# A change to a kernel

A Trainium2 kernel in raw Bass. Each change is traced through the code before it is run; then its result is given, and at the end why.

## The inputs

From the reference program:

~~~python
kernel_name = 'mk_macaron_d1_jaxref_r8_f1ea65'
~~~

The reference program's inputs, by name, type and shape:

~~~text
L0_attn_x: float32 [16, 512, 128]
L0_attn_w_q: float32 [128, 1024]
L0_attn_w_k: float32 [128, 1024]
L0_attn_w_v: float32 [128, 1024]
L0_attn_w_proj: float32 [1024, 128]
L0_attn_b_proj: float32 [128]
L0_attn_ln_gamma: float32 [128]
L0_attn_ln_beta: float32 [128]
L0_ffn_w_gate: float32 [352, 128]
L0_ffn_w_up: float32 [352, 128]
L0_ffn_w_down: float32 [128, 352]
~~~

## The kernel

This version passes the check below. Parts that the changes do not touch are left out, as marked.

~~~python
from contextlib import ExitStack
import concourse.bass as bass
from concourse import mybir
F32 = mybir.dt.float32
F32R = mybir.dt.float32r
ALU = mybir.AluOpType
ACT = mybir.ActivationFunctionType
AX = mybir.AxisListType
B, S, D = 16, 512, 128
NH, HD = 16, 64
PAIRS = NH // 2
NP = B * PAIRS
FF = 352
T = S // 128
# ... lines 15 to 26 left out
    def sb(self, name, shape, dt=F32):
        return self.ctx.enter_context(self.nc.sbuf_tensor(name, shape, dt))
    def ps(self, name, shape):
        return self.ctx.enter_context(self.nc.psum_tensor(name, shape, F32))
    def sem(self, name):
        return self.ctx.enter_context(self.nc.semaphore(name))
# ... lines 33 to 36 left out
def there(n, count):
    return not isinstance(n, int) or 0 <= n < count
def wait(eng, sem, count):
    if not isinstance(count, int) or count > 0:
        eng.wait_ge(sem, count)
class FirstLayer:
# ... lines 43 to 47 left out
    turn_h, down, add = (10, 12, 14, 15), 16, 17
    mom, scale, apply, turn_xm, xf, y0, beta = 18, 19, 20, 21, 22, 22, 32
class LastLayer:
    lead = -1
    mom, scale, apply, gamma = 14, 16, 17, 18
# ... lines 53 to 56 left out
    turn_h, down, add = (49, 50, 51, 52), 54, 55
def batch_at(layer, slot, b, t):
    c = b + layer.lead - slot // 32
    return [c] if slot % 32 == t and 0 <= c < B else []
# ... lines 61 to 64 left out
def half(n):
    return slice(64 * n, 64 * n + 64)
def tiles(ap):
    return ap.rearrange("p (t d) -> p t d", t=T)
def each_tile(ap):
    return ap[:, :].rearrange("p (o d) -> p o d", o=1).broadcast_to([128, T, D])
class Norm:
# ... lines 72 to 85 left out
    def moments(self, nc, dve, c, src):
        v = nc.vector
        for t in range(T):
            ins = v.bn_stats(self.stats[:, t, :], src[:, t * D:(t + 1) * D])
        ins.then_inc(self.s_stats, 1)
        dve.wait_ge(self.s_stats, c + 1)
        v.scalar_tensor_tensor(self.mean[:, :], self.stats[:, :, 1], -1.0, self.stats[:, :, 4], ALU.mult, ALU.subtract)
        for t in range(T):
            ins = v.bn_aggr(self.mv[:, t, :], self.stats[:, t, :])
        ins.then_inc(self.s_mom, 1)
        dve.wait_ge(self.s_mom, c + 1)
        v.tensor_scalar(self.mean[:, :], self.mean[:, :], 0.5, None, ALU.mult)
        v.tensor_scalar(self.var[:, :], self.mv[:, :, 1], self.eps, None, ALU.add).then_inc(self.s_var, 1)
    def scales(self, nc, pool, neg_half, c):
        g = nc.gpsimd
        pool.wait_ge(self.s_var, c + 1)
        g.tensor_tensor(self.rstd[:, :], self.var[:, :], neg_half[:, 0:T], ALU.pow).then_inc(self.s_rstd, 1)
        pool.wait_ge(self.s_rstd, c + 1)
        g.tensor_tensor(self.off[:, :], self.mean[:, :], self.rstd[:, :], ALU.mult).then_inc(self.s_off, 1)
    def apply(self, nc, act, c, dst, src):
        act.wait_ge(self.s_off, c + 1)
        for t in range(T):
            ins = nc.scalar.activation(dst[:, t * D:(t + 1) * D], src[:, t * D:(t + 1) * D], ACT.Identity,
                                       scale=self.rstd[:, t:t + 1], bias=self.off[:, t:t + 1])
        ins.then_inc(self.s_out, 1)
class Quant:
    def __init__(self, mem, name, n):
        self.amax, self.scale, self.tie, self.inv = (
            mem.sb(f"{name}_{k}", [128, n]) for k in ("amax", "scale", "tie", "inv"))
# ... lines 115 to 122 left out
    def maxima(self, nc, dve, c, val, b):
# ... lines 124 to 127 left out
        v.tensor_scalar(self.scale[:, b], self.amax[:, b], -SIXTH, -1e-12, ALU.mult, ALU.min).then_inc(self.s_scales, 1)
        dve.wait_ge(self.s_scales, c + 1)
        v.reciprocal(self.inv[:, b], self.tie[:, b]).then_inc(self.s_inv, 1)
    def divide(self, nc, pool, c, val, b):
        pool.wait_ge(self.s_inv, c + 1)
        nc.gpsimd.tensor_tensor(blocks(val), blocks(val), per_block(self.inv[:, b], b.stop - b.start),
                                ALU.mult).then_inc(self.s_scaled, 1)
    def magics(self, nc, act, c, magic, val):
        act.wait_ge(self.s_scaled, c + 1)
        nc.scalar.activation(magic, val, ACT.Abs, scale=STEPS).then_inc(self.s_magic, 1)
    def round(self, nc, dve, c, magic, val):
        dve.wait_ge(self.s_magic, c + 1)
        nc.vector.scalar_tensor_tensor(val, magic, LEAST, val, ALU.max, ALU.add).then_inc(self.s_added, 1)
        dve.wait_ge(self.s_added, c + 1)
        nc.vector.scalar_tensor_tensor(val, magic, LEAST, val, ALU.max, ALU.subtract).then_inc(self.s_grid, 1)
    def rescale(self, nc, pool, c, val, b):
        pool.wait_ge(self.s_grid, c + 1)
        nc.gpsimd.tensor_tensor(blocks(val), blocks(val), per_block(self.scale[:, b], b.stop - b.start),
                                ALU.mult).then_inc(self.s_quant, 1)
class Ffn:
# ... lines 148 to 154 stand in the diff
        self.hqT = mem.sb(f"{name}hqT", [128, FT, S])
        self.pF = mem.ps(f"{name}pF", [128, S])
        self.qx = Quant(mem, f"{name}qx", T * XB)
        self.qh = Quant(mem, f"{name}qh", T * HB)
        self.s_xqT_ps = mem.sem(f"{name}s_xqT_ps")
        self.s_xqT = mem.sem(f"{name}s_xqT")
# ... lines 161 to 178 left out
    def pe_turn(self, dst, src):
        return self.nc.tensor.transpose(dst, src, self.ident[:, :])
    def pe_x(self, pe, c):
        pe.wait_ge(self.qx.s_quant, c + 1)
        for t in range(T):
            ins = self.pe_turn(self.pF[:, t * D:(t + 1) * D], self.xn[:, t * D:(t + 1) * D])
        ins.then_inc(self.s_xqT_ps, 1)
    def pe_gate(self, pe, c, k):
# ... lines 187 to 190 left out
        for n in range(2):
            ins = self.nc.tensor.matmul(self.bank(c, k)[half(n), 0:FF], self.xqT[:, k * 128 + 64 * n:k * 128 + 64 * n + 64],
                                        self.wguT[:, 0, 0:FF], start=True, stop=True)
        ins.then_inc(self.s_gate, 1)
    def pe_up(self, pe, c, k):
# ... lines 196 to 201 left out
        for n in range(2):
            ins = self.nc.tensor.matmul(self.bank(c, k)[half(n), 0:FF], self.xqT[:, k * 128 + 64 * n:k * 128 + 64 * n + 64],
                                        self.wguT[:, 1, 0:FF], start=True, stop=True)
        ins.then_inc(self.s_up, 1)
    def pe_h(self, pe, c, k):
# ... lines 207 to 212 left out
        row = self.row(k)
        for ch in range(FT):
            f0 = min(ch * 128, FF - 128)
            ins = self.nc.tensor.transpose(self.pF[:, ch * 128:(ch + 1) * 128], row[:, f0:f0 + 128], self.ident[:, :])
        ins.then_inc(self.s_hT_ps, 1)
    def pe_down(self, pe, c):
        pe.wait_ge(self.s_hT, 4 * c + 4)
        for t in range(T):
            for ch in range(FT):
                for n in range(2):
                    ins = self.nc.tensor.matmul(self.pF[half(n), t * D:(t + 1) * D],
                                                self.hqT[:, ch, t * 128 + 64 * n:t * 128 + 64 * n + 64],
                                                self.wdT[:, ch, :], start=ch == 0, stop=ch == FT - 1)
        ins.then_inc(self.s_down, 1)
    def act_x(self, act, c):
        act.wait_ge(self.s_xqT_ps, c + 1)
        self.nc.scalar.activation(self.xqT[:, :], self.pF[:, :], ACT.Copy).then_inc(self.s_xqT, 1)
    def act_tanh(self, act, c, k):
        act.wait_ge(self.s_gate, 4 * c + k + 1)
        self.nc.scalar.activation(self.row(k), self.bank(c, k)[:, 0:FF], ACT.Tanh, scale=0.5).then_inc(self.s_tanh, 1)
    def act_h(self, act, c, k):
        act.wait_ge(self.s_hT_ps, 4 * c + k + 1)
        self.nc.scalar.activation(self.hqT[:, :, k * 128:(k + 1) * 128],
                                  self.pF[:, 0:FP].rearrange("p (c k) -> p c k", c=FT), ACT.Copy).then_inc(self.s_hT, 1)
# ... lines 237 to 240 left out
    def dve_silu(self, dve, c, k):
        dve.wait_ge(self.s_tanh, 4 * c + k + 1)
        self.nc.vector.scalar_tensor_tensor(self.row(k), self.row(k), 1.0, self.bank(c, k)[:, 0:FF],
                                            ALU.add, ALU.mult).then_inc(self.s_silu, 1)
    def dve_h(self, dve, c, k):
        dve.wait_ge(self.s_up, 4 * c + k + 1)
        self.nc.vector.scalar_tensor_tensor(self.row(k), self.row(k), 0.5, self.bank(c, k)[:, 0:FF],
                                            ALU.mult, ALU.mult).then_inc(self.s_h, 1)
# ... lines 249 to 265 left out
def make_program(nc, x_in, w_q, w_k, w_v, w_proj, b_proj, gamma_in, beta_in, w_gate, w_up, w_down, out):
    v, a, g, pe_ = nc.vector, nc.scalar, nc.gpsimd, nc.tensor
    x_g = x_in.rearrange("b (t p) d -> b p t d", p=128)
    out_g = out.rearrange("b (t p) d -> b p t d", p=128)
    KT = S // 128
    GP = 4
    ROUNDS = KT * (NP // GP)
    SCALE = float(HD) ** -0.5
    NW = FT * FP
    def steps(eng, body):
# ... lines 276 to 290 stand in the diff
        neg_half = m.sb("neg_half", [128, T])
        gamma = m.sb("gamma", [128, D])
        beta = m.sb("beta", [128, D])
# ... lines 294 to 300 stand in the diff
        sel = m.sb("sel", [128, 2, 128], F32R)
        xin = m.sb("xin", [128, T * D])
# ... lines 303 to 318 stand in the diff
        REC = m.sb("REC", [128, 4, 4])
        RC = m.sb("RC", [128, 2, 4, 4], F32R)
        RROW = m.sb("RROW", [128, S], F32R)
        nmax = [m.sb(f"nmax{i}", [128, 2, KT], F32R) for i in range(2)]
        pS = m.ps("pS", [128, 2, S])
        pX = m.ps("pX", [128, 2, S])
        pO = m.ps("pO", [128, S])
        pM = m.ps("pM", [128, S])
        F = Ffn(nc, m, "F", ident, wguT, wdT, 0)
        L = Ffn(nc, m, "L", ident, wguT, wdT, 1)
        F.spare, F.alone = (F.pF, pO, pM, pS[:, 0, :]), 0
        L.spare, L.alone = (L.pF, pO, pM, pS[:, 0, :]), B - 1
        norm_x = Norm(m, "nx", 1e-5)
        norm_x1 = Norm(m, "nx1", 1e-5)
        norm_y = Norm(m, "ny", 1e-6)
        norm_x2 = Norm(m, "nx2", 1e-5)
        s_ident = m.sem("s_ident")
        s_const = m.sem("s_const")
# ... lines 337 to 342 stand in the diff
        s_one = m.sem("s_one")
        s_zero = m.sem("s_zero")
        s_ones = m.sem("s_ones")
        s_x = m.sem("s_x")
        s_x1 = m.sem("s_x1")
# ... lines 348 to 360 stand in the diff
        s_va = m.sem("s_va")
        s_qlo = m.sem("s_qlo")
        s_klo = m.sem("s_klo")
        s_xs = m.sem("s_xs")
        s_max = m.sem("s_max")
        s_sh = m.sem("s_sh")
# ... lines 367 to 370 left out
        s_ot = m.sem("s_ot")
        s_l = m.sem("s_l")
        s_lrow = m.sem("s_lrow")
        s_lc = m.sem("s_lc")
        s_rec = m.sem("s_rec")
        s_rhi = m.sem("s_rhi")
        s_rlo = m.sem("s_rlo")
        s_rrow = m.sem("s_rrow")
        s_rb = m.sem("s_rb")
# ... lines 380 to 385 stand in the diff
                wraw = L.h[:, 0:NW].rearrange("p (k f) -> p k f", k=3)
                sp.dma_start(tiles(xin[:, :]), x_g[0]).then_inc(s_x, 16)
                sp.wait_ge(s_pad, 1)
                for k, w in enumerate((w_gate, w_up)):
                    sp.dma_start(wraw[:, k, 0:256].rearrange("p (t d) -> p t d", t=2),
                                 w[0:256, :].rearrange("(t p) d -> p t d", p=128)).then_inc(s_wraw, 16)
# ... lines 392 to 399 stand in the diff
                sp.wait_ge(s_ones, 5)
                def body(b, p, bpar):
                    i = PAIRS * b + p
                    new = 1 - p % 2
                    if p % 2 == 1 and there(i - 2, NP):
                        sp.wait_ge(s_rlo, i // 2)
                        for j in range(4):
                            for hl in range(2):
                                r = 4 * hl + j
                                sp.dma_start(RROW[r:r + 1, :].bitcast(F32), RC[:, hl, j, :].bitcast(F32)).then_inc(s_rrow, 16)
                    if there(i + 1, NP):
                        sp.wait_ge(s_max, 4 * (i + 2))
                        for hd in range(2):
                            sp.dma_start(SH[new][64 * hd:64 * hd + 1, :].bitcast(F32),
                                         nmax[new][:, hd, :].bitcast(F32)).then_inc(s_sh, 16)
                    if p == 4 and there(b + 2, B) and there(b + 1, B):
                        sp.wait_ge(s_x1, b + 2)
                        sp.dma_start(tiles(xin[:, :]), x_g[b + 2]).then_inc(s_x, 16)
                    if p == 6 and there(b - 2, B):
                        sp.wait_ge(s_res, b - 1)
                        sp.dma_start(out_g[b - 2], tiles(X2[b % 2][:, :])).then_inc(s_out, 16)
                    if p % 2 == 0 and there(i - 1, NP):
                        sp.wait_ge(s_lrow, i // 2)
                        for j in range(4):
                            sp.dma_start(LC[:, j, :], LROW[32 * j:32 * j + 1, :]).then_inc(s_lc, 16)
                steps(sp, body)
                sp.wait_ge(s_out, 16 * B)
            @block.gpsimd
            def _(pool):
                g.memset(L.h[:, 0:NW], 0.0).then_inc(s_pad, 1)
# ... lines 430 to 434 left out
                g.memset(ones[:, :], 1.0).then_inc(s_one, 1)
                pool.wait_ge(s_one, 1)
# ... lines 437 to 442 left out
                def first_ffn(b, t):
                    for c, k in parts_at(FirstLayer, FirstLayer.divide_h, b, t):
                        F.pool_divide_h(pool, c, k)
                    for c, k in parts_at(FirstLayer, FirstLayer.rescale_h, b, t):
                        F.pool_rescale_h(pool, c, k)
                    for c in batch_at(FirstLayer, FirstLayer.scale, b, t):
                        norm_x1.scales(nc, pool, neg_half, c)
# ... lines 450 to 456 stand in the diff
                                        ALU.add).then_inc(s_x1b, 1)
                    for c in batch_at(FirstLayer, FirstLayer.scale_x, b, t):
                        if c > 0:
                            norm_x.scales(nc, pool, neg_half, c)
                    for c in batch_at(FirstLayer, FirstLayer.divide_x, b, t):
                        if c > 0:
# ... lines 463 to 466 left out
                def last_ffn(b, t):
                    for c, k in parts_at(LastLayer, LastLayer.divide_h, b, t):
                        L.pool_divide_h(pool, c, k)
                    for c, k in parts_at(LastLayer, LastLayer.rescale_h, b, t):
                        L.pool_rescale_h(pool, c, k)
                    for c in batch_at(LastLayer, LastLayer.scale, b, t):
                        norm_y.scales(nc, pool, neg_half, c)
# ... lines 474 to 483 stand in the diff
                        L.pool_divide_x(pool, c)
                    for c in batch_at(LastLayer, LastLayer.rescale_x, b, t):
                        L.pool_rescale_x(pool, c)
                def body(b, p, bpar):
                    i = PAIRS * b + p
                    par = p % 2
                    for s in range(KT):
                        if s == 0 and p % 2 == 1 and there(i - 2, NP):
                            pool.wait_ge(s_rec, i // 2)
                            wait(pool, s_rrow, 128 * (i // 2 - 1))
                            g.tensor_tensor(RC[:, 0, :, :], REC[:, :, :],
                                            ones[:, 0:16].rearrange("p (h t) -> p h t", h=4), ALU.mult).then_inc(s_rhi, 1)
                            pool.wait_ge(s_rhi, i // 2)
                            g.tensor_tensor(RC[:, 1, :, :], REC[:, :, :], RC[:, 0, :, :].bitcast(F32),
                                            ALU.subtract).then_inc(s_rlo, 1)
                        first_ffn(b, 4 * p + s)
                        last_ffn(b, 4 * p + s)
                        if s == 1 and there(i, NP):
                            pool.wait_ge(s_exp, 4 * i + 2)
                            wait(pool, s_l, (i - 3) // 2 + 1)
                            for hd in range(2):
                                ins = g.tensor_tensor(ES[i % 3][:, hd, :], E[0][:, hd, :], E[1][:, hd, :], ALU.add)
                            ins.then_inc(s_add, 1)
                        if s > 1 and there(i, NP):
                            pool.wait_ge(s_exp, 4 * i + s + 1)
                            pool.wait_ge(s_add, 3 * i + s - 1)
                            for hd in range(2):
                                ins = g.tensor_tensor(ES[i % 3][:, hd, :], ES[i % 3][:, hd, :], E[s][:, hd, :], ALU.add)
                            ins.then_inc(s_add, 1)
                steps(pool, body)
            @block.scalar
            def _(act):
# ... lines 516 to 518 left out
                for k in range(3):
                    act.wait_ge(s_wT_ps, k + 1)
                    src = (pO, pM, pX[:, 0, :])[k]
                    dst = wguT[:, k, :] if k < 2 else wdT[:, :, :].rearrange("p t d -> p (t d)")
                    a.activation(dst, src[:, 0:FP], ACT.Copy, scale=1.0 if k < 2 else 0.5).then_inc(s_wT, 1)
                def first_ffn_psum(b, t):
                    for c in batch_at(FirstLayer, FirstLayer.turn_x + 1, b, t):
                        F.act_x(act, c)
                    for c, k in parts_behind(FirstLayer, FirstLayer.gate, b, t):
                        F.act_tanh(act, c, k)
                    for c, k in parts_behind(FirstLayer, FirstLayer.turn_h, b, t):
# ... lines 530 to 536 stand in the diff
                    for c, k in parts_behind(LastLayer, LastLayer.gate, b, t):
                        L.act_tanh(act, c, k)
                    for c, k in parts_behind(LastLayer, LastLayer.turn_h, b, t):
                        L.act_h(act, c, k)
# ... lines 541 to 549 stand in the diff
                    for c in batch_at(FirstLayer, FirstLayer.magic_x, b, t):
                        if c > 0:
                            F.act_magic_x(act, c)
                def last_ffn(b, t):
# ... lines 554 to 560 stand in the diff
                        L.act_magic_x(act, c)
                def body(b, p, bpar):
                    i = PAIRS * b + p
                    for s in range(KT):
                        t = 4 * p + s
                        first_ffn_psum(b, t)
                        last_ffn_psum(b, t)
                        if there(i, NP):
                            act.wait_ge(s_scores, 4 * i + s + 1)
                            wait(act, s_pv, 4 * i - 3 + s)
                            wait(act, s_add, 3 * i - 2 + max(s - 1, 0))
# ... lines 572 to 591 stand in the diff
                        last_ffn(b, t)
                steps(act, body)
            @block.vector
            def _(dve):
                for i in range(2):
                    v.memset(SH[i][:, :].bitcast(F32), 0.0)
                v.memset(RROW[:, :].bitcast(F32), 0.0)
                v.memset(onesr[:, :].bitcast(F32), 1.0).then_inc(s_ones, 1)
# ... lines 600 to 602 left out
                for j in range(2):
                    for hd in range(2):
                        r = 2 * j + hd
                        v.tensor_tensor(sel[0:8, j, half(hd)], ident[0:8, r:r + 1].broadcast_to([8, 64]),
                                        ident[0:8, 4 + r:5 + r].broadcast_to([8, 64]), ALU.add).then_inc(s_ones, 1)
# ... lines 608 to 615 left out
                def maxima(x, px, t):
                    if there(x, NP):
                        dve.wait_ge(s_xs, 4 * x + t + 1)
                        if t == 0:
                            wait(dve, s_sh, 32 * (x - 1))
                        v.tensor_reduce(nmax[px % 2][:, :, t:t + 1], pX[:, :, :], AX.X, ALU.max,
                                        negate=True).then_inc(s_max, 1)
                def first_ffn_psum(b, t):
# ... lines 624 to 627 left out
                    for c in batch_at(FirstLayer, FirstLayer.add, b, t):
                        dve.wait_ge(F.s_down, c + 1)
                        v.tensor_tensor(X1[c % 3][:, :], F.pF[:, :], xin[:, :], ALU.add).then_inc(s_x1, 1)
                def last_ffn_psum(b, t):
                    for c, k in parts_behind(LastLayer, LastLayer.gate, b, t):
                        L.dve_silu(dve, c, k)
                    for c, k in parts_behind(LastLayer, LastLayer.up, b, t):
                        L.dve_h(dve, c, k)
                    for c in batch_at(LastLayer, LastLayer.add, b, t):
# ... lines 637 to 642 stand in the diff
                        F.dve_round_h(dve, c, k)
                    for c in batch_at(FirstLayer, FirstLayer.mom, b, t):
                        dve.wait_ge(s_x1, c + 1)
                        norm_x1.moments(nc, dve, c, X1[c % 3])
                    for c in batch_at(FirstLayer, FirstLayer.mom_x, b, t):
# ... lines 648 to 657 left out
                def last_ffn(b, t):
                    for c, k in parts_at(LastLayer, LastLayer.max_h, b, t):
                        L.dve_max_h(dve, c, k)
                    for c, k in parts_at(LastLayer, LastLayer.round_h, b, t):
                        L.dve_round_h(dve, c, k)
                    for c in batch_at(LastLayer, LastLayer.mom, b, t):
                        dve.wait_ge(s_yacc, PAIRS // 2 * (c + 1))
                        norm_y.moments(nc, dve, c, Yacc[c % 2])
# ... lines 666 to 676 stand in the diff
                    for c in batch_at(LastLayer, LastLayer.max_x, b, t):
                        dve.wait_ge(norm_x2.s_out, c + 1)
                        L.dve_max_x(dve, c)
                    for c in batch_at(LastLayer, LastLayer.round_x, b, t):
                        L.dve_round_x(dve, c)
                def body(b, p, bpar):
                    i = PAIRS * b + p
                    par = p % 2
                    for s in range(KT):
                        t = 4 * p + s
                        if s == 0 and p % 2 == 1 and there(i - 2, NP):
                            dve.wait_ge(s_lc, 64 * (i // 2))
                            v.reciprocal(REC[:, :, :], LC[:, :, :]).then_inc(s_rec, 1)
# ... lines 690 to 709 stand in the diff
                            dve.wait_ge(s_proj, (i - 3) // 2)
                            dve.wait_ge(s_y0, bo + 1)
                            wait(dve, s_yacc, (i - 5) // 2)
                            v.tensor_tensor(Yacc[yp][:, :], pX[:, 0, :], Yacc[yp][:, :], ALU.add).then_inc(s_yacc, 1)
                        first_ffn(b, t)
# ... lines 715 to 717 left out
            def _(pe):
                pe.wait_ge(s_ident, 3)
                pe.wait_ge(L.qh.s_quant, 1)
                for k in range(3):
                    dst = (pO, pM, pX[:, 0, :])[k]
# ... lines 723 to 733 stand in the diff
                        pe.wait_ge(s_qlo, i + 1)
# ... lines 735 to 741 stand in the diff
                            ins = pe_.matmul(pS[:, hd, :], lhs, qq[half(hd), :], start=n == 0, stop=n == 3)
                    ins.then_inc(s_scores, 1)
                def for_maxima(x, px, t):
                    if there(x, NP):
                        if t == 0:
# ... lines 747 to 753 stand in the diff
                        ins.then_inc(s_xs, 1)
                def times_v(i, p, kt):
                    if there(i, NP):
                        of, j = (p // GP) % 2, p % GP
                        if j == 0:
# ... lines 759 to 764 stand in the diff
                            ins = pe_.matmul(pO[half(hd), :], VA[of][:, kt, j * 128 + 64 * hd:j * 128 + 64 * hd + 64],
                                             E[kt][:, hd, :], start=kt == 0, stop=kt == KT - 1)
                        ins.then_inc(s_pv, 1)
# ... lines 768 to 774 stand in the diff
                            ins = pe_.matmul(pM[r:r + 32, :], ones[:, 0:32], ES[(i - 2 + j) % 3][:, hd, :], start=True, stop=True)
                    ins.then_inc(s_l, 1)
                def project(i, p):
                    po = (p - 5) % PAIRS
                    pe.wait_ge(s_norm, i - 3)
                    pe.wait_ge(s_max, 4 * min(i + 2, NP))
                    wait(pe, s_yacc, (i - 5) // 2)
                    for t in range(T):
                        for j in range(2):
                            for n in range(2):
                                ins = pe_.matmul(pX[half(n), 0, t * 128:(t + 1) * 128],
                                                 ON[j][:, t * 128 + 64 * n:t * 128 + 64 * n + 64], wp[:, po + j, :],
                                                 start=j == 0, stop=j == 1)
# ... lines 788 to 794 stand in the diff
                            pe.wait_ge(s_wT, 3)
                        F.pe_gate(pe, c, k)
                    for c, k in parts_at(FirstLayer, FirstLayer.up, b, t):
                        F.pe_up(pe, c, k)
                    for c, k in parts_at(FirstLayer, FirstLayer.turn_h, b, t):
                        F.pe_h(pe, c, k)
                    for c in batch_at(FirstLayer, FirstLayer.down, b, t):
                        F.pe_down(pe, c)
                    for c in batch_at(FirstLayer, FirstLayer.turn_xm, b, t):
# ... lines 804 to 810 stand in the diff
                        wait(pe, s_res, c)
                        L.pe_x(pe, c)
                    for c, k in parts_at(LastLayer, LastLayer.gate, b, t):
                        L.pe_gate(pe, c, k)
                    for c, k in parts_at(LastLayer, LastLayer.up, b, t):
                        L.pe_up(pe, c, k)
                    for c, k in parts_at(LastLayer, LastLayer.turn_h, b, t):
                        L.pe_h(pe, c, k)
                    for c in batch_at(LastLayer, LastLayer.down, b, t):
# ... lines 820 to 876 stand in the diff
        "L0_attn_ln_gamma", "L0_attn_ln_beta", "L0_ffn_w_gate", "L0_ffn_w_up", "L0_ffn_w_down"]
def kernel(**inputs):
    import numpy as _np
    import concourse.bacc as _bacc
    from concourse import mybir as _mybir
# ... lines 882 to 892 left out
~~~

## The check

Each version is built for the chip and then run in the instruction-level simulator with its race detector on. The run must end, and the outputs must be finite and agree with the reference within bounds. A version can fail by a data race, a semaphore race, a deadlock, NaN or inf, wrong values, a read of memory that it has not written, or a refusal by the build. The simulator fills memory that was never written with NaN and refuses most reads of bytes that still belong to an earlier tile. The race detector takes semaphore waits and drains, with what follows from them, as order. Queue order serves between TensorE's matmuls and transposes, except in the row-tile case below; on another engine it does not order a compute instruction's write after an earlier compute instruction's read, whatever the distance. It also counts as data races, when nothing orders them, two engines on one PSUM bank and 32-partition quadrant, reads included; two matmuls from different row tiles of one tiling mode into one bank and quadrant; and two Pool instructions in which different Q7 cores both read or both write the same 16 partitions, the cores being counted from each operand's start partition. A wait on an engine's compute instruction covers its earlier compute instructions. Most reads of SBUF or PSUM bytes last written under another tensor's name are refused, padding included.

## Change 1, to the kernel above

~~~diff
--- before.py
+++ after.py
@@ -148,7 +148,6 @@
     def __init__(self, nc, mem, name, ident, wguT, wdT, w0):
         self.nc, self.ident, self.wguT, self.wdT, self.w0 = nc, ident, wguT, wdT, w0
         self.xn = mem.sb(f"{name}xn", [128, T * D])
-        self.xm = mem.sb(f"{name}xm", [128, T * D])
         self.xqT = mem.sb(f"{name}xqT", [128, S])
         self.h = mem.sb(f"{name}h", [128, T * FF])
         self.mag = mem.sb(f"{name}mag", [128, T * FF])
@@ -276,15 +275,14 @@
         for b in range(-2, B + 2):
             for p in range(PAIRS):
                 body(b, p, b % 2)
+    def v_place(r):
+        c, k = r // 8, r % 8
+        p, s = ((-2, 0), (-1, 0), (0, 0), (0, 3), (1, 0), (2, 0), (3, 0), (4, 0))[k]
+        return PAIRS * c + p, 3 if c == 0 and k < 2 else s
     def rounds_at(i, s):
-        if s == 2:
-            return {-1: (0,), 0: (2,)}.get(i, ())
-        if s == 3:
-            return (1,) if i == -1 else (i + 3,) if 0 <= i < ROUNDS - 3 else ()
-        return ()
-    def round_place(i, p, bpar, r):
-        k = r if r < 4 else p + 3
-        return k % 4, (k // 4) % 2, (bpar if k < 8 else 1 - bpar) if k >= 3 else 0
+        return [r for r in range(max(i - 8, 0), min(i + 9, ROUNDS)) if v_place(r) == (i, s)]
+    def rounds_until(i, s):
+        return sum(v_place(r) <= (i, s) for r in range(ROUNDS))
     with ExitStack() as scope:
         m = Mem(nc, scope)
         ident = m.sb("ident", [128, 128])
@@ -294,7 +292,8 @@
         bproj = m.sb("bproj", [128, D])
         wguT = m.sb("wguT", [128, 2, FP])
         wdT = m.sb("wdT", [128, FT, D])
-        w_raw = m.sb("w_raw", [128, 3, NH * HD])
+        wv = m.sb("wv", [128, NH * HD])
+        W = [m.sb(f"W{k}", [128, 2, NH * HD], F32R) for k in ("hi", "lo")]
         wp = m.sb("wp", [128, PAIRS, D])
         ones = m.sb("ones", [128, 128])
         onesr = m.sb("onesr", [128, 128], F32R)
@@ -303,16 +302,17 @@
         X1 = [m.sb(f"X1{i}", [128, T * D]) for i in range(3)]
         Yacc = [m.sb(f"Yacc{i}", [128, T * D]) for i in range(2)]
         X2 = [m.sb(f"X2{i}", [128, T * D]) for i in range(2)]
-        xf = [m.sb(f"xf{i}", [128, S]) for i in range(2)]
-        QH = [m.sb(f"QH{i}", [128, S], F32R) for i in range(4)]
-        QL = [m.sb(f"QL{i}", [128, S], F32R) for i in range(4)]
-        KH = [m.sb(f"KH{i}", [128, S], F32R) for i in range(4)]
-        KL = [m.sb(f"KL{i}", [128, S], F32R) for i in range(4)]
+        xf = m.sb("xf", [128, S])
+        xs = [m.sb(f"xs{k}", [128, S], F32R) for k in ("hi", "lo")]
+        QH = [m.sb(f"QH{i}", [128, S], F32R) for i in range(3)]
+        QL = [m.sb(f"QL{i}", [128, S], F32R) for i in range(3)]
+        KH = [m.sb(f"KH{i}", [128, S], F32R) for i in range(3)]
+        KL = [m.sb(f"KL{i}", [128, S], F32R) for i in range(3)]
         SH = [m.sb(f"SH{i}", [128, S], F32R) for i in range(2)]
         VA = [m.sb(f"VA{i}", [128, KT, S]) for i in range(2)]
         E = [m.sb(f"E{kt}", [128, 2, S]) for kt in range(KT)]
         ES = [m.sb(f"ES{i}", [128, 2, S]) for i in range(3)]
-        OT = [m.sb(f"OT{i}", [128, S]) for i in range(4)]
+        OT = [m.sb(f"OT{i}", [128, S]) for i in range(3)]
         ON = [m.sb(f"ON{i}", [128, S]) for i in range(2)]
         LROW = m.sb("LROW", [128, S])
         LC = m.sb("LC", [128, 4, 4])
@@ -337,6 +337,8 @@
         s_wraw = m.sem("s_wraw")
         s_raw = m.sem("s_raw")
         s_pad = m.sem("s_pad")
+        s_whi = m.sem("s_whi")
+        s_wlo = m.sem("s_wlo")
         s_wT_ps = m.sem("s_wT_ps")
         s_wT = m.sem("s_wT")
         s_wp = m.sem("s_wp")
@@ -348,13 +350,14 @@
         s_x1b = m.sem("s_x1b")
         s_xmT_ps = m.sem("s_xmT_ps")
         s_xf = m.sem("s_xf")
+        s_xlo = m.sem("s_xlo")
         s_y0 = m.sem("s_y0")
         s_gam = m.sem("s_gam")
         s_x2 = m.sem("s_x2")
         s_res = m.sem("s_res")
         s_out = m.sem("s_out")
-        s_q = m.sem("s_q")
-        s_k = m.sem("s_k")
+        s_side = m.sem("s_side")
+        s_qk = m.sem("s_qk")
         s_v = m.sem("s_v")
         s_qhi = m.sem("s_qhi")
         s_khi = m.sem("s_khi")
@@ -380,6 +383,7 @@
         s_norm = m.sem("s_norm")
         s_proj = m.sem("s_proj")
         s_yacc = m.sem("s_yacc")
+        raw = [E[k][:, :, :].rearrange("p h n -> p (h n)") for k in range(2)]
         with nc.Block() as block:
             @block.sync
             def _(sp):
@@ -392,8 +396,8 @@
                     sp.dma_start(wraw[0:FF - 256, k, 256:384], w[256:FF, :]).then_inc(s_wraw, 16)
                 sp.dma_start(wraw[:, 2, 0:256], w_down[:, 0:256]).then_inc(s_wraw, 16)
                 sp.dma_start(wraw[:, 2, 256 + FP - FF:FP], w_down[:, 256:FF]).then_inc(s_wraw, 16)
-                for k, w in enumerate((w_q, w_k, w_v)):
-                    sp.dma_start(w_raw[:, k, :], w).then_inc(s_raw, 16)
+                for dst, w in ((raw[0], w_q), (raw[1], w_k), (wv[:, :], w_v)):
+                    sp.dma_start(dst, w).then_inc(s_raw, 16)
                 sp.dma_start(wp[:, :, :], w_proj.rearrange("(j p) d -> p j d", p=128)).then_inc(s_wp, 16)
                 for dst, src in ((gamma, gamma_in), (beta, beta_in), (bproj, b_proj)):
                     sp.dma_start(dst[:, :], src.rearrange("(a d) -> a d", a=1).broadcast_to([128, D])).then_inc(s_const, 16)
@@ -450,7 +454,7 @@
                     for c in batch_at(FirstLayer, FirstLayer.y0, b, t):
                         pool.wait_ge(norm_x1.s_out, c + 1)
                         wait(pool, norm_y.s_out, c - 1)
-                        g.tensor_tensor(tiles(Yacc[c % 2][:, :]), tiles(F.xm[:, :]), each_tile(bproj),
+                        g.tensor_tensor(tiles(Yacc[c % 2][:, :]), tiles(F.xn[:, :]), each_tile(bproj),
                                         ALU.add).then_inc(s_y0, 1)
                     for c in batch_at(FirstLayer, FirstLayer.beta, b, t):
                         g.tensor_tensor(tiles(X1[c % 3][:, :]), tiles(X1[c % 3][:, :]), each_tile(beta),
@@ -474,10 +478,10 @@
                     for c in batch_at(LastLayer, LastLayer.gamma, b, t):
                         if c < B - 1:
                             pool.wait_ge(norm_y.s_out, c + 1)
-                            g.tensor_tensor(tiles(L.xm[:, :]), tiles(L.xm[:, :]), each_tile(gamma), ALU.mult).then_inc(s_gam, 1)
+                            g.tensor_tensor(tiles(L.xn[:, :]), tiles(L.xn[:, :]), each_tile(gamma), ALU.mult).then_inc(s_gam, 1)
                             pool.wait_ge(s_gam, c + 1)
                             wait(pool, s_out, 16 * (c - 1))
-                            g.tensor_tensor(X2[c % 2][:, :], L.xm[:, :], X1[c % 3][:, :], ALU.add).then_inc(s_x2, 1)
+                            g.tensor_tensor(X2[c % 2][:, :], L.xn[:, :], X1[c % 3][:, :], ALU.add).then_inc(s_x2, 1)
                     for c in batch_at(LastLayer, LastLayer.scale_x, b, t):
                         norm_x2.scales(nc, pool, neg_half, c)
                     for c in batch_at(LastLayer, LastLayer.divide_x, b, t):
@@ -530,7 +534,8 @@
                         F.act_h(act, c, k)
                     for c in batch_at(FirstLayer, FirstLayer.xf, b, t):
                         act.wait_ge(s_xmT_ps, c + 1)
-                        a.activation(xf[c % 2][:, :], F.pF[:, :], ACT.Copy).then_inc(s_xf, 1)
+                        a.activation(xs[0][:, :], F.pF[:, :], ACT.Copy)
+                        a.activation(xf[:, :], F.pF[:, :], ACT.Copy).then_inc(s_xf, 1)
                 def last_ffn_psum(b, t):
                     for c in batch_at(LastLayer, LastLayer.turn_x + 1, b, t):
                         L.act_x(act, c)
@@ -541,9 +546,14 @@
                 def first_ffn(b, t):
                     for c, k in parts_at(FirstLayer, FirstLayer.magic_h, b, t):
                         F.act_magic_h(act, c, k)
+                    for c in batch_at(FirstLayer, FirstLayer.down, b, t):
+                        if c == 0:
+                            act.wait_ge(s_raw, 48)
+                            for k in range(2):
+                                a.activation(W[0][:, k, :], raw[k], ACT.Copy).then_inc(s_whi, 1)
                     for c in batch_at(FirstLayer, FirstLayer.apply, b, t):
                         wait(act, s_y0, c)
-                        norm_x1.apply(nc, act, c, F.xm, X1[c % 3])
+                        norm_x1.apply(nc, act, c, F.xn, X1[c % 3])
                     for c in batch_at(FirstLayer, FirstLayer.apply_x, b, t):
                         if c > 0:
                             norm_x.apply(nc, act, c, F.xn, xin)
@@ -554,7 +564,7 @@
                     for c, k in parts_at(LastLayer, LastLayer.magic_h, b, t):
                         L.act_magic_h(act, c, k)
                     for c in batch_at(LastLayer, LastLayer.apply, b, t):
-                        norm_y.apply(nc, act, c, L.xm, Yacc[c % 2])
+                        norm_y.apply(nc, act, c, L.xn, Yacc[c % 2])
                     for c in batch_at(LastLayer, LastLayer.apply_x, b, t):
                         norm_x2.apply(nc, act, c, L.xn, X2[c % 2])
                     for c in batch_at(LastLayer, LastLayer.magic_x, b, t):
@@ -572,20 +582,18 @@
                             a.activation(E[s][:, :, :], pS[:, :, :], ACT.Exp).then_inc(s_exp, 1)
                         if s == 0 and there(i - 1, NP):
                             act.wait_ge(s_pv, 4 * i)
-                            wait(act, s_norm, i - 4)
-                            a.activation(OT[(p - 1) % 4][:, :], pO[:, :], ACT.Copy).then_inc(s_ot, 1)
-                        if s == 0 and there(i + 2, NP):
-                            act.wait_ge(s_q, i + 3)
-                            a.activation(QH[(p + 2) % 4][:, :], pM[:, :], ACT.Copy, scale=SCALE).then_inc(s_qhi, 1)
+                            wait(act, s_norm, i - 3)
+                            a.activation(OT[(i - 1) % 3][:, :], pO[:, :], ACT.Copy).then_inc(s_ot, 1)
                         if s == 1 and there(i + 2, NP):
-                            act.wait_ge(s_k, i + 3)
-                            a.activation(KH[(p + 2) % 4][:, :], pM[:, :], ACT.Copy).then_inc(s_khi, 1)
+                            act.wait_ge(s_qk, i + 3)
+                            a.activation(QH[(i + 2) % 3][:, :], pM[:, :], ACT.Copy, scale=SCALE).then_inc(s_qhi, 1)
+                            a.activation(KH[(i + 2) % 3][:, :], pO[:, :], ACT.Copy).then_inc(s_khi, 1)
                         if s == 2 and p % 2 == 0 and there(i - 1, NP):
                             act.wait_ge(s_l, i // 2)
                             wait(act, s_lc, 64 * (i // 2 - 1))
                             a.activation(LROW[:, :], pM[:, :], ACT.Copy).then_inc(s_lrow, 1)
                         for r in rounds_at(i, s):
-                            kt, of, _ = round_place(i, p, bpar, r)
+                            kt, of = r % 4, (r // 4) % 2
                             act.wait_ge(s_v, r + 1)
                             a.activation(VA[of][:, kt, :], pM[:, :], ACT.Copy).then_inc(s_va, 1)
                         first_ffn(b, t)
@@ -637,6 +645,14 @@
                         dve.wait_ge(L.s_down, c + 1)
                         v.tensor_tensor(X2[c % 2][:, :], L.pF[:, :], X2[c % 2][:, :], ALU.add).then_inc(s_res, 1)
                 def first_ffn(b, t):
+                    for c in batch_at(FirstLayer, FirstLayer.xf, b, t):
+                        dve.wait_ge(s_xf, c + 1)
+                        v.tensor_tensor(xs[1][:, :], F.pF[:, :], xs[0][:, :].bitcast(F32), ALU.subtract).then_inc(s_xlo, 1)
+                    for c in batch_at(FirstLayer, FirstLayer.down, b, t):
+                        if c == 0:
+                            for k in range(2):
+                                dve.wait_ge(s_whi, k + 1)
+                                v.tensor_tensor(W[1][:, k, :], raw[k], W[0][:, k, :].bitcast(F32), ALU.subtract).then_inc(s_wlo, 1)
                     for c, k in parts_at(FirstLayer, FirstLayer.max_h, b, t):
                         F.dve_max_h(dve, c, k)
                     for c, k in parts_at(FirstLayer, FirstLayer.round_h, b, t):
@@ -666,11 +682,11 @@
                     for c in batch_at(LastLayer, LastLayer.gamma, b, t):
                         if c == B - 1:
                             dve.wait_ge(norm_y.s_out, c + 1)
-                            v.tensor_tensor(tiles(L.xm[:, :]), tiles(L.xm[:, :]), each_tile(gamma), ALU.mult).then_inc(s_gam, 1)
+                            v.tensor_tensor(tiles(L.xn[:, :]), tiles(L.xn[:, :]), each_tile(gamma), ALU.mult).then_inc(s_gam, 1)
                             dve.wait_ge(s_gam, c + 1)
                             dve.wait_ge(s_x1b, c + 1)
                             wait(dve, s_out, 16 * (c - 1))
-                            v.tensor_tensor(X2[c % 2][:, :], L.xm[:, :], X1[c % 3][:, :], ALU.add).then_inc(s_x2, 1)
+                            v.tensor_tensor(X2[c % 2][:, :], L.xn[:, :], X1[c % 3][:, :], ALU.add).then_inc(s_x2, 1)
                     for c in batch_at(LastLayer, LastLayer.mom_x, b, t):
                         dve.wait_ge(s_x2, c + 1)
                         norm_x2.moments(nc, dve, c, X2[c % 2])
@@ -690,20 +706,19 @@
                         if s == 3 and there(i - 3, NP):
                             dve.wait_ge(s_rb, i - 2)
                             wait(dve, s_proj, (i - 3) // 2)
-                            v.tensor_tensor(ON[(p - 3) % 2][:, :], OT[(p - 3) % 4][:, :], pM[:, :], ALU.mult).then_inc(s_norm, 1)
+                            v.tensor_tensor(ON[(p - 3) % 2][:, :], OT[(i - 3) % 3][:, :], pM[:, :], ALU.mult).then_inc(s_norm, 1)
                         first_ffn_psum(b, t)
                         last_ffn_psum(b, t)
                         if s < 2:
                             maxima(i + 1, p + 1, s + 2)
                         else:
                             maxima(i + 2, p, s - 2)
-                        if s == 0 and there(i + 2, NP):
+                        if s == 1 and there(i + 2, NP):
                             dve.wait_ge(s_qhi, i + 3)
-                            v.scalar_tensor_tensor(QL[(p + 2) % 4][:, :], pM[:, :], SCALE, QH[(p + 2) % 4][:, :].bitcast(F32),
+                            v.scalar_tensor_tensor(QL[(i + 2) % 3][:, :], pM[:, :], SCALE, QH[(i + 2) % 3][:, :].bitcast(F32),
                                                    ALU.mult, ALU.subtract).then_inc(s_qlo, 1)
-                        if s == 1 and there(i + 2, NP):
                             dve.wait_ge(s_khi, i + 3)
-                            v.scalar_tensor_tensor(KL[(p + 2) % 4][:, :], pM[:, :], 1.0, KH[(p + 2) % 4][:, :].bitcast(F32),
+                            v.scalar_tensor_tensor(KL[(i + 2) % 3][:, :], pO[:, :], 1.0, KH[(i + 2) % 3][:, :].bitcast(F32),
                                                    ALU.mult, ALU.subtract).then_inc(s_klo, 1)
                         if s == 1 and p % 2 == 1 and there(i - 4, NP):
                             bo, yp = (b, bpar) if p >= 4 else (b - 1, 1 - bpar)
@@ -723,11 +738,16 @@
                     for ch in range(FT):
                         ins = F.pe_turn(dst[:, ch * 128:(ch + 1) * 128], L.h[:, k * FP + ch * 128:k * FP + (ch + 1) * 128])
                     ins.then_inc(s_wT_ps, 1)
-                def per_head(k, p, x):
-                    for hd in range(2):
-                        ins = pe_.matmul(pM[half(hd), :], w_raw[:, k, p * 128 + 64 * hd:p * 128 + 64 * hd + 64], x,
-                                         start=True, stop=True)
-                    return ins
+                def query_key(i, p, turn):
+                    cols = slice(p * 128, p * 128 + 128)
+                    if turn == 1:
+                        pe.wait_ge(s_side, i + 1)
+                    for n, (w, x) in enumerate(((0, 0), (0, 1), (1, 0))):
+                        for side in range(2):
+                            k = (side + turn) % 2
+                            ins = pe_.matmul((pM, pO)[k][:, :], W[w][half(side), k, cols], xs[x][half(side), :],
+                                             start=turn == 0 and n == 0, stop=turn == 1 and n == 2)
+                    ins.then_inc(s_side if turn == 0 else s_qk, 1)
                 def scores(i, p, kt):
                     cols = slice(kt * 128, kt * 128 + 128)
                     if kt == 0:
@@ -735,7 +755,7 @@
                         pe.wait_ge(s_klo, i + 1)
                         pe.wait_ge(s_sh, 32 * (i + 1))
                     wait(pe, s_exp, 4 * i + kt)
-                    f = p % 4
+                    f = i % 3
                     for n, (kk, qq) in enumerate(((KH[f], QH[f]), (KH[f], QL[f]), (KL[f], QH[f]), (onesr, SH[p % 2]))):
                         for hd in range(2):
                             lhs = kk[half(hd), :] if n == 3 else kk[half(hd), cols]
@@ -747,7 +767,7 @@
                             pe.wait_ge(s_khi, x + 1)
                             wait(pe, s_yacc, (x - 5) // 2)
                         wait(pe, s_max, 4 * x + t)
-                        f = px % 4
+                        f = x % 3
                         for hd in range(2):
                             ins = pe_.matmul(pX[:, hd, :], QH[f][half(hd), :].rearrange("p (q t) -> p t q", t=KT)[:, t, :], KH[f][half(hd), :],
                                              start=True, stop=True)
@@ -759,6 +779,7 @@
                             pe.wait_ge(s_va, i + kt + 1)
                         if kt == 0:
                             wait(pe, s_ot, i)
+                            pe.wait_ge(s_klo, min(i + 3, NP))
                         if not there(i + 1, NP):
                             pe.wait_ge(s_exp, 4 * i + kt + 1)
                         for hd in range(2):
@@ -768,7 +789,7 @@
                 def row_sums(i):
                     pe.wait_ge(s_add, 3 * i)
                     wait(pe, s_norm, min(i - 3, NP))
-                    pe.wait_ge(s_klo, min(i + 3, NP))
+                    pe.wait_ge(s_qlo, min(i + 3, NP))
                     for j in range(2):
                         for hd in range(2):
                             r = 32 * (2 * j + hd)
@@ -788,7 +809,7 @@
                     ins.then_inc(s_proj, 1)
                 def first_ffn(b, t):
                     for c in batch_at(FirstLayer, FirstLayer.turn_x, b, t):
-                        wait(pe, s_xf, c)
+                        wait(pe, s_xlo, c)
                         F.pe_x(pe, c)
                     for c, k in parts_at(FirstLayer, FirstLayer.gate, b, t):
                         if c == 0 and k == 0:
@@ -804,7 +825,7 @@
                         pe.wait_ge(norm_x1.s_out, c + 1)
                         pe.wait_ge(s_x1, c + 1)
                         for n in range(T):
-                            ins = F.pe_turn(F.pF[:, n * D:(n + 1) * D], F.xm[:, n * D:(n + 1) * D])
+                            ins = F.pe_turn(F.pF[:, n * D:(n + 1) * D], F.xn[:, n * D:(n + 1) * D])
                         ins.then_inc(s_xmT_ps, 1)
                 def last_ffn(b, t):
                     for c in batch_at(LastLayer, LastLayer.turn_x, b, t):
@@ -820,57 +841,57 @@
                         L.pe_down(pe, c)
                 def body(b, p, bpar):
                     i = PAIRS * b + p
-                    x = xf[bpar if p + 2 < PAIRS else 1 - bpar][:, :]
-                    p2 = (p + 2) % PAIRS
                     for s in range(KT):
                         if there(i, NP):
                             scores(i, p, s)
                         if s == 3 and there(i - 3, NP):
                             pe.wait_ge(s_rrow, 128 * ((i - 1) // 2))
                             pe.wait_ge(s_lrow, min(i, NP) // 2)
-                            pe.wait_ge(s_klo, min(i + 3, NP))
+                            pe.wait_ge(s_qlo, min(i + 3, NP))
                             wait(pe, s_norm, i - 3)
                             pe_.matmul(pM[:, :], sel[0:64, (i - 3) % 2, :], RROW[0:64, :], start=True, stop=True).then_inc(s_rb, 1)
+                        if s == 1 and there(i + 2, NP):
+                            if p == 6:
+                                pe.wait_ge(s_xlo, b + 2)
+                            if i == -2:
+                                pe.wait_ge(s_wlo, 2)
+                                pe.wait_ge(s_wp, 16)
+                                pe.wait_ge(s_ones, 5)
+                                pe.wait_ge(s_one, 1)
+                            wait(pe, s_va, rounds_until(i, 0))
+                            wait(pe, s_ot, i)
+                            query_key(i + 2, (p + 2) % PAIRS, 0)
                         if s < 2:
                             for_maxima(i + 1, p + 1, s + 2)
                         else:
                             for_maxima(i + 2, p + 2, s - 2)
+                        if s == 1 and there(i + 2, NP):
+                            query_key(i + 2, (p + 2) % PAIRS, 1)
                         if s == 0:
                             times_v(i - 1, (p - 1) % PAIRS, KT - 1)
-                        else:
-                            times_v(i, p, s - 1)
-                        if s == 0 and there(i + 2, NP):
-                            if p == 6:
-                                pe.wait_ge(s_xf, b + 2)
-                            if i == -2:
-                                pe.wait_ge(s_raw, 48)
-                                pe.wait_ge(s_wp, 16)
-                                pe.wait_ge(s_ones, 5)
-                                pe.wait_ge(s_one, 1)
-                            wait(pe, s_va, min(i + 3, ROUNDS) if i > 0 else 2 if i == 0 else 0)
-                            per_head(0, p2, x).then_inc(s_q, 1)
-                        if s == 1 and there(i + 2, NP):
-                            pe.wait_ge(s_qlo, i + 3)
-                            per_head(1, p2, x).then_inc(s_k, 1)
+                        if s == 2:
+                            times_v(i, p, 0)
+                            times_v(i, p, 1)
+                        if s == 3:
+                            times_v(i, p, 2)
+                        if s == 1 and p % 2 == 1 and there(i - 4, NP):
+                            project(i, p)
                         first_ffn(b, 4 * p + s)
                         last_ffn(b, 4 * p + s)
-                        if s == 1 and p % 2 == 1 and there(i - 4, NP):
-                            project(i, p)
                         if s == 2 and p % 2 == 0 and there(i - 1, NP):
                             row_sums(i)
                         for r in rounds_at(i, s):
-                            kt, of, xb = round_place(i, p, bpar, r)
-                            pe.wait_ge(s_klo, min(i + 3, NP))
+                            kt, of = r % 4, (r // 4) % 2
                             wait(pe, s_va, r)
-                            if there(i - 3, NP):
-                                pe.wait_ge(s_norm, i - 2)
-                            elif i == 2:
+                            pe.wait_ge(s_qlo, i + 3 if s == 3 else i + 2)
+                            wait(pe, s_norm, i - 2 if s == 3 else i - 3)
+                            if i == 3:
                                 pe.wait_ge(s_lrow, 1)
-                            if p == 5:
+                            if p == 6:
                                 pe.wait_ge(s_xf, b + 2)
                             for n in range(2):
-                                ins = pe_.matmul(pM[half(n), :], xf[xb][:, kt * 128 + 64 * n:kt * 128 + 64 * n + 64],
-                                                 w_raw[:, 2, of * S:of * S + S], start=True, stop=True)
+                                ins = pe_.matmul(pM[half(n), :], xf[:, kt * 128 + 64 * n:kt * 128 + 64 * n + 64],
+                                                 wv[:, of * S:of * S + S], start=True, stop=True)
                             ins.then_inc(s_v, 1)
                 steps(pe, body)
 _INS = ["L0_attn_x", "L0_attn_w_q", "L0_attn_w_k", "L0_attn_w_v", "L0_attn_w_proj", "L0_attn_b_proj",
~~~

### Trace

1. Hunks in order.
 - `xm` goes; `xn` now serves both norms of each Ffn.
 - `v_place`, `rounds_at` and `rounds_until` place the V rounds anew.
 - `w_raw` becomes `wv` plus F32R `W[0..1]`. `xf` becomes single and `xs[0..1]` is new.
 - QH, QL, KH, KL and OT go from 4 to 3 slots.
 - Semaphores s_whi, s_wlo, s_xlo, s_side and s_qk are added; s_q and s_k go.
 - `raw` views E[0] and E[1]; SP loads w_q and w_k there.
 - Pool, ACT, DVE and PE switch from xm to xn. ACT and DVE build xs and W.
 - K goes to pO, Q to pM, both at s==1.
 - PE: `query_key` in two turns, times_v moved to s = 2, 2, 3 and the next 0, project moved ahead of the FFN, row_sums and rb wait on s_qlo.

2. Space, bytes per partition: xm −4096, weights +8192 (12288 to 4096+16384), xf −2048, xs +4096, QH/QL/KH/KL −8192, OT −2048. The net is −4096, so nothing grows.

3. `raw` and `W`. SP writes E[0], E[1] and wv, reaching s_raw 48. ACT waits `s_raw, 48` and writes W[0]; DVE waits `s_whi, k + 1` and writes W[1]; PE waits `s_wlo, 2` at i = −2, s = 1. wv is first read by round 0 at (−2, 3), after that wait, so the chain covers it. Could exp of pair 0 overwrite raw early? Exp waits s_scores, which follows PE's s_wlo wait. The bytes stay under E's name.

4. `query_key` legality and row tiles. Each operand is 64 partitions of F32R from 0 or 64, with 128 columns by 512, the shape scores already uses. Turn 0 sends rows 0-63 to pM and rows 64-127 to pO; turn 1 swaps them. Do two row tiles meet in one bank? Turn 1 waits `s_side, i + 1`, carried by turn 0's last matmul. The start flag falls once per bank (turn 0, n = 0), and for_maxima between the turns writes only pX. All three hi/lo products cover both halves, so the sum over 128 rows is complete. rb uses row tile 0 on pM at s==3 and waits s_qlo i+3, which follows s_qk.

5. pM before turn 0.
 - At p = 0-4, 6 and 7 the last writer is the V round at s = 0, and `rounds_until(i, 0)` counts it: i = −1 gives 1, i = 0 gives 3, matching rounds 0, 1 and 2.
 - p = 5 has no round. The last reader there is norm of body i−1 at s = 3, and no s_norm wait stands before turn 0. Is it open? for_maxima(i+1, t=2) at s = 0 waits s_max 4(i+1)+2, which is DVE's maxima of body i−1, s = 3, issued after that norm. A wait on a compute instruction covers the earlier compute instructions of its engine, so the read is ordered.

6. pO before turn 0 and after it. `wait(pe, s_ot, i)` covers the OT copy of pair i−1. Afterwards `times_v` kt 0 waits `s_klo, min(i + 3, NP)`. With no times_v at i = −2 and −1, the next turn 0 is covered by s_max 2 and 6, which follow KL in DVE order. Earlier use of pM and pO by F's gate for batch 0 is followed by DVE's xlo, which PE awaits at i = −2.

7. V rounds on pM. Round (0,3) comes after rb and waits s_norm i−2 and s_qlo i+3. Rounds at s = 0 wait s_norm i−3, s_qlo i+2 and s_va r. LROW of i = 2 is closed by `s_lrow, 1` at i = 3; later ones are closed by rb's s_lrow wait. row_sums at s = 2 has s_qlo i+3, which implies the Q read, and the round before it was awaited by query_key. VA[0] is needed at i = 8c: kt 0 and 1 at s = 2 and kt 2 at s = 3 use rounds of −2, −1 and 0; kt 3 at (1,0) uses round (0,3), issued earlier. No cycle forms. VA[1] is last read at (8c, 0) and first rewritten at (8c+1, 0).

8. Rings of three. QH[(i+2)%3] replaces pair i−1, whose scores precede s_qk on PE; the readers use i%3 and x%3. OT[(i−1)%3] replaces pair i−4, whose norm is count i−3, as waited. Does ACT deadlock on that? The norm sits at (i−1, 3), and its chain of rb, RROW, RC, REC and LC rests on LROW from an earlier body. Nothing in it needs ACT at body i.

9. xs and xf single-buffered. With s_xlo b+2 awaited at p = 6, the batch is b+1 and slot 22 is p = 5, s = 2. Query pair 7 is read at p = 5, s = 1, before turn_xm in the same PE slot; ACT's copies wait s_xmT_ps, which covers those reads and the V rounds up to p = 4. DVE reads pF only after s_xf, and the next pe_x waits s_xlo c.

10. Exp and times_v. scores(i, 2) waits s_exp 4i+2, which covers E[0] and E[1] for the two times_v calls; scores(i, 3) covers E[2]. Exp at s waits s_pv 4i−3+s, which body i−1 or s = 0 of body i supplies. project moved ahead waits s_max 4(i+2), which DVE issues at s = 1 before QL and KL, so DVE does not hold it.

11. L.xn. norm_x2.apply follows s_x2 through its moments, so gamma and the add have read it. norm_y.apply of batch c falls at slot 49 of batch c−1, when turn_h starts; turn_x is earlier, and ACT's own act_x wait on s_xqT_ps covers pe_x.

12. F.xn. norm_x1.apply follows s_down through s_x1, so pe_x has read it. Can norm_x.apply of batch c+1 overwrite it before turn_xm (21) and y0 (22)? If scale_x falls at or after t = 22, Pool issues y0 before it and s_off covers y0; ACT's xf copy at 22 covers turn_xm. The slots of mom_x, scale_x and apply_x are left out. The xin load for c+1 waits s_x1 from slot 17, so they come late, but the exact value is not shown.

13. PSUM pairs: ACT on pO (KH) beside DVE on pM (QL) are different banks; each DVE read waits on the ACT read of its bank. The Trainium skill sets that rule by bank and quadrant.

14. No printed line fails. The riskiest access is norm_x.apply into F.xn against y0's read, closed only by Pool order through s_off if scale_x is at or after slot 22. The riskiest one fully in view, pM at p = 5, is closed by s_max in for_maxima. A pass is expected; a data race on F.xn would be the first alternative.

Verdict before the run: it passes the check (chance of passing: 76 in 100).

### Result

The version passed the check. It also gave the right result on a Trainium2 chip.

## Why change 1 passed

A near version failed with a data race:

~~~text
PsumBankConflict: PSUM bank conflict (core 0): PE WRITE(pO) and the earlier PE WRITE(pO) both use PSUM bank 4, partitions 0-31, and nothing orders them: the earlier instruction is PE instruction #75 and engine PE is only synchronized with PE instructions through #69. PSUM collision: two Tensor Engine matmuls from different row tiles (stationary operands at SBUF partitions 64 and 0, tiling mode 64x128) write the same PSUM bank quadrant (partitions 0-127 and 0-127) without ordering. The PE array runs different row tiles of one tiling mode concurrently; on trn2 this is NRT error 1004 (PSUM_COLLISION) at 4 or more fp32 columns per matmul and silently wrong sums at 1-2 columns.
[cut]
~~~

From that version to this one:

~~~diff
--- before.py
+++ after.py
@@ -357,4 +357,5 @@
         s_res = m.sem("s_res")
         s_out = m.sem("s_out")
+        s_side = m.sem("s_side")
         s_qk = m.sem("s_qk")
         s_v = m.sem("s_v")
@@ -738,13 +739,14 @@
                         ins = F.pe_turn(dst[:, ch * 128:(ch + 1) * 128], L.h[:, k * FP + ch * 128:k * FP + (ch + 1) * 128])
                     ins.then_inc(s_wT_ps, 1)
-                def query_key(p):
+                def query_key(i, p, turn):
                     cols = slice(p * 128, p * 128 + 128)
-                    for turn in range(2):
-                        for n, (w, x) in enumerate(((0, 0), (0, 1), (1, 0))):
-                            for side in range(2):
-                                k = (side + turn) % 2
-                                ins = pe_.matmul((pM, pO)[k][:, :], W[w][half(side), k, cols], xs[x][half(side), :],
-                                                 start=turn == 0 and n == 0, stop=turn == 1 and n == 2)
-                    return ins
+                    if turn == 1:
+                        pe.wait_ge(s_side, i + 1)
+                    for n, (w, x) in enumerate(((0, 0), (0, 1), (1, 0))):
+                        for side in range(2):
+                            k = (side + turn) % 2
+                            ins = pe_.matmul((pM, pO)[k][:, :], W[w][half(side), k, cols], xs[x][half(side), :],
+                                             start=turn == 0 and n == 0, stop=turn == 1 and n == 2)
+                    ins.then_inc(s_side if turn == 0 else s_qk, 1)
                 def scores(i, p, kt):
                     cols = slice(kt * 128, kt * 128 + 128)
@@ -849,8 +851,4 @@
                             wait(pe, s_norm, i - 3)
                             pe_.matmul(pM[:, :], sel[0:64, (i - 3) % 2, :], RROW[0:64, :], start=True, stop=True).then_inc(s_rb, 1)
-                        if s < 2:
-                            for_maxima(i + 1, p + 1, s + 2)
-                        else:
-                            for_maxima(i + 2, p + 2, s - 2)
                         if s == 1 and there(i + 2, NP):
                             if p == 6:
@@ -863,5 +861,11 @@
                             wait(pe, s_va, rounds_until(i, 0))
                             wait(pe, s_ot, i)
-                            query_key((p + 2) % PAIRS).then_inc(s_qk, 1)
+                            query_key(i + 2, (p + 2) % PAIRS, 0)
+                        if s < 2:
+                            for_maxima(i + 1, p + 1, s + 2)
+                        else:
+                            for_maxima(i + 2, p + 2, s - 2)
+                        if s == 1 and there(i + 2, NP):
+                            query_key(i + 2, (p + 2) % PAIRS, 1)
                         if s == 0:
                             times_v(i - 1, (p - 1) % PAIRS, KT - 1)
~~~

The likeliest break is `query_key`. Turn 0 sends stationary rows 0-63 to pM and rows 64-127 to pO; turn 1 swaps the banks. Each bank is therefore written by two row tiles of one tiling mode.

The near version ran both turns in one loop with no wait. Its message reports two PE writes of pO, bank 4, "from different row tiles (stationary operands at SBUF partitions 64 and 0, tiling mode 64x128)". PE was synchronized only through #69, and the earlier write is #75. The pair is likely the last of turn 0's six matmuls (rows 64-127 into pO) and turn 1's first (rows 0-63 into pO).

Here turn 0's last matmul increments `s_side`, and turn 1 begins with `pe.wait_ge(s_side, i + 1)`. That matmul's completion covers the earlier five. `for_maxima` now stands between the turns; it writes only pX and does not order the pair. Neighbouring `rb`, row tile 0 on pM, waits `s_qlo` at i + 3, which follows `s_qk`.

The deciding rule is that queue order does not protect two row tiles of one tiling mode writing one bank and quadrant. The check and the message state it, and the Trainium skill's PSUM page agrees: software must synchronize them.

The trace in hindsight. Step 5 is loose: `v_place` puts rounds 0 and 1 at s = 3 of bodies −2 and −1, so those two bodies have no V round at s = 0, though `rounds_until` still counts every round issued before turn 0. Step 4 decided it: it asks whether two row tiles meet in one bank and closes that with `s_side`, the line the near version lacks. Step 14 ranks F.xn and pM at p = 5 as riskier, but no run shows either failing.

Step 12 left the slot of `scale_x` open because that line is not printed; the pass settles that doubt for the checker. Step 11 also rests on LastLayer's left-out `turn_x`, step 6 on the left-out `bank`, and step 9 on FirstLayer's left-out `lead`, though the printed `s_xlo` wait at p = 6 fits a lead of 1.

To carry over. When a change splits a contraction into 64-row halves that accumulate into one PSUM bank, check that a semaphore wait from which the completion of the first half's last matmul follows, or an explicit drain, stands before the other half's first write to that bank.
